# A change to a kernel

A Trainium2 kernel in raw Bass. Each change is traced through the code before it is run; then its result is given, and at the end why.

## The inputs

From the reference program:

~~~python
kernel_name = 'mk_gnn_resnorm_d2_gnn_r16_531f1e'
_drawn_inputs = setup_inputs
def setup_inputs(seed: int=0):
    np.random.seed(seed)
    _w = jnp.asarray
    def _rec_inputs():
        import jax
        import jax.numpy as jnp
        _gk = jax.random.key(seed)
        x = -0.000202 + 1 * jax.random.normal(jax.random.fold_in(_gk, 1), (6250, 64), jnp.float32)
        src = jax.random.randint(jax.random.fold_in(_gk, 2), (200000,), 0, 6250, jnp.int32)
        dst = jax.random.randint(jax.random.fold_in(_gk, 3), (200000,), 0, 6250, jnp.int32)
        _o = jnp.argsort(dst, stable=True)
        src = src[_o]
        dst = dst[_o]
        edge_attr3_2x64 = jax.random.uniform(jax.random.fold_in(_gk, 12), (200000, 2, 64), jnp.float32, 0.0, 1)
        return (x, src, dst, edge_attr3_2x64)
    x, src, dst, edge_attr3_2x64 = _rec_inputs()
    def _L0_gnn_setup():
        import jax, jax.numpy as jnp
        import numpy as np
        BETA = 0.2
        GAMMA = 0.95
        N_NODES = 6250
        N_EDGES = 100000
        D = 64
        key = jax.random.key(seed)
        k1, k2, k3, k4 = jax.random.split(key, 4)
        z = jax.random.normal(k1, (N_NODES, D), dtype=jnp.float32)
        e = jax.random.uniform(k2, (N_EDGES, 2, D), dtype=jnp.float32)
        src = jax.random.randint(k3, (N_EDGES,), 0, N_NODES, dtype=jnp.int64)
        dst = jax.random.randint(k4, (N_EDGES,), 0, N_NODES, dtype=jnp.int64)
        return {'z': z, 'e': e, 'src': src, 'dst': dst}
    _L0_gnn_all = _L0_gnn_setup()
    _L0_gnn_in = {k: v for k, v in _L0_gnn_all.items() if k in ()}
    del _L0_gnn_all
    def _L1_gnn_setup():
        import jax, jax.numpy as jnp
        import numpy as np
        N_NODES = 3125
        N_EDGES = 25000
        FEAT = 64
        HEADS = 4
        key = jax.random.key(seed)
        k = jax.random.split(key, 7)
        x = jax.random.normal(k[0], (N_NODES, FEAT), dtype=jnp.float32)
        edge_index = jax.random.randint(k[1], (2, N_EDGES), 0, N_NODES, dtype=jnp.int32)
        s = 1.0 / np.sqrt(FEAT)
        Wq = jax.random.normal(k[2], (HEADS, FEAT, FEAT), dtype=jnp.float32) * s
        Wk = jax.random.normal(k[3], (HEADS, FEAT, FEAT), dtype=jnp.float32) * s
        Wv = jax.random.normal(k[4], (HEADS, FEAT, FEAT), dtype=jnp.float32) * s
        Wout = jax.random.normal(k[5], (FEAT, FEAT), dtype=jnp.float32) * s
        return {'x': x, 'Wq': Wq, 'Wk': Wk, 'Wv': Wv, 'Wout': Wout, 'edge_index': edge_index}
    _L1_gnn_all = _L1_gnn_setup()
    _L1_gnn_in = {k: v for k, v in _L1_gnn_all.items() if k in ('Wq', 'Wk', 'Wv', 'Wout')}
    del _L1_gnn_all
    return {'x': x, 'src': src, 'dst': dst, 'edge_attr3_2x64': edge_attr3_2x64, 'L1_gnn_Wq': _L1_gnn_in['Wq'], 'L1_gnn_Wk': _L1_gnn_in['Wk'], 'L1_gnn_Wv': _L1_gnn_in['Wv'], 'L1_gnn_Wout': _L1_gnn_in['Wout']}
def setup_inputs(seed=0):
    import zlib
    import numpy as np
    out = dict(_drawn_inputs(seed))
    spreads = {}
    factors = {}
    for name, (base, spread) in spreads.items():
        noise = np.random.default_rng([zlib.crc32(name.encode()), seed]).standard_normal(out[name].shape)
        drawn = base * np.exp(spread * noise) if base else spread * noise
        out[name] = jnp.asarray(drawn.astype(out[name].dtype))
    for name, factor in factors.items():
        out[name] = (out[name] * factor).astype(out[name].dtype)
    return out
~~~

## The kernel

This version passes the check below. Parts that the changes do not touch are left out, as marked.

~~~python
from contextlib import ExitStack
import numpy as np
import concourse.bass as bass
from concourse import mybir
ALU = mybir.AluOpType
ACT = mybir.ActivationFunctionType
F32 = mybir.dt.float32
BF16 = mybir.dt.bfloat16
I32 = mybir.dt.int32
AX_X = mybir.AxisListType.X
P = 128
CPP = 4
CH = P * CPP
BETA, GAMMA = 0.2, 0.95
MASKED = -1.0e30
NO_MAX = 1.0e25
FMAX = 3.4028234663852886e38
def gnn_resnorm_kernel(nc, x, src, dst, edge, Wq, Wk, Wv, Wout, out):
    N, D = x.shape
    E = src.shape[0]
    H = Wq.shape[0]
    NB = -(-N // P)
    NPAD = NB * P
    GN = P // H // 2
    NG = NPAD // GN
    NW = NG // 2
    WPB = P // (2 * GN)
    HP = P // 2
    D2 = 2 * D
    EW = D2 + 1
    FULL = E // CH
    SJ = 2 * CPP
    SC = P * SJ
    NS = -(-E // SC)
    TAIL = (E - (NS - 1) * SC) // CPP
    S1 = 7
    UN = 28
    HEAD = UN
    RQ = 7
    W = 24
    QT = 32
    LANES = NB
    S2 = 8
    SB = 3
    U2 = 48
    H2 = 7
    NCH = FULL + 1
    NC = -(-NCH // S2) * S2
    NBL = NC // S2
    EPAD = NC * CH
    TP_ = NC // CPP
    assert NS % UN == 0 and UN % S1 == 0 and UN % (4 * RQ) == 0 and 0 < TAIL <= P and (E - (NS - 1) * SC) % CPP == 0 and NC % CPP == 0
    assert NS * SC == EPAD and 2 * TP_ == NS and (NCH - H2) % U2 == 0 and NBL > SB and E - FULL * CH > 0 and (E - FULL * CH) % CPP == 0 and 2 * W <= D and NS % 4 == 0
    UG = -(-NB // 4)
    LAST = N - (NB - 1) * P
    ctx = ExitStack()
    with ctx:
        def sb(name, shape, dt=F32):
            return ctx.enter_context(nc.sbuf_tensor(name, shape, dt))
        def pb(name):
            return ctx.enter_context(nc.psum_tensor(name, [P, 512], F32))
        def sem(name):
            return ctx.enter_context(nc.semaphore(name))
        dst_turned = nc.dram_tensor("dst_turned", [EPAD], F32, kind="Internal").ap()
        codes_dram = nc.dram_tensor("codes_dram", [3, EPAD + 4 * SC], BF16, kind="Internal").ap()
        x1_dram = nc.dram_tensor("x1_dram", [NPAD, D], F32, kind="Internal").ap()
        visits_dram = nc.dram_tensor("visits_dram", [7 * NC], I32, kind="Internal").ap()
        big = sb("big", [P, (NW + 1) * P])
        AN = NPAD + 2 * W
        acc = big[:, 0:2 * AN].rearrange("p (q n) -> p q n", q=2)
        t0 = 2 * AN
        e_sb = [big[:, t0 + k * SC:t0 + (k + 1) * SC].rearrange("p (h c e) -> p h c e", h=2, c=CPP) for k in range(S1)]
        RE = CPP * CH
        src_raw = big[0:TP_, t0:t0 + RE].bitcast(I32)
        lo_a = big[0:TP_, t0 + RE:t0 + 2 * RE].bitcast(I32)
        lo_b = big[0:TP_, t0 + 2 * RE:t0 + 3 * RE].bitcast(I32)
        src_hi = big[0:TP_, t0 + RE:t0 + 2 * RE]
        sums = big[:, t0:t0 + NB * EW]
        t1 = t0 + max(S1 * SC, NB * EW)
        dst_all = big[0:TP_, t1:t1 + RE]
        dst_low = big[0:TP_, t1 + RE:t1 + 2 * RE]
        tmp = big[:, t1:t1 + NB * D]
        U = big[0:D, :]
        assert t1 + 2 * RE <= (NW + 1) * P and 3 * RE <= S1 * SC
        x1 = sb("x1", [P, NB * D])
        x1v = x1[:, :].rearrange("p (b d) -> p b d", d=D)
        tmpv = tmp[:, :].rearrange("p (b d) -> p b d", d=D)
        stat = sb("stat", [P, 4 * NB])
        ident = sb("ident", [P, P])
# ... lines 90 to 94 left out
        words = sb("words", [TP_, 4 * CPP], I32)
        wv = sb("wv", [P, H, D])
        wo = sb("wo", [P, D])
        A = sb("A", [D, H, D])
        O = sb("O", [P, (NW + 1) * D])
        l_st = sb("l_st", [P, NW + 1])
        nm_st = sb("nm_st", [P, NW + 1])
        present = O[:, 0:AN]
# ... lines 103 to 109 left out
        HB = RE // 2
# ... lines 111 to 113 left out
        XS = sb("XS", [P, S2 * CPP * D])
# ... lines 115 to 117 left out
        dst_bs = sb("dst_bs", [P, 4 * CH], I32)
        dst_b = [big[D:96, k * S2 * CH:(k + 1) * S2 * CH] for k in range(SB)]
        idx2 = [dst_bs[:, 3 * CH + k * S2 * CPP:3 * CH + (k + 1) * S2 * CPP] for k in range(SB)]
        assert SB * S2 * CH <= t0 and SB * S2 * CPP <= CH
        dst_perm = big[0:TP_, t1 + RE:t1 + 2 * RE]
        XT = [sb(f"XT{k}", [96, CH]) for k in range(2)] + [dst_bs[0:96, 0:CH].bitcast(F32)]
        wq, wk, wqT, wkT = (XT[k][0:D, a:a + H * D].rearrange("f (h d) -> f h d", h=H) for k in range(2) for a in (0, H * D))
# ... lines 125 to 127 left out
        Pm = sb("Pm", [P, CH])
        PT = sb("PT", [P, CH])
        PmX = sb("PmX", [P, CH])
        PTX = PmX
# ... lines 132 to 145 left out
        HH = SJ * LANES // 2
# ... lines 147 to 156 left out
        part = dst_bs[:, 3 * CH:3 * CH + 7 * W].bitcast(F32)
        ones = sb("ones", [P, 1])
        TB = 4
        TG = -(-NB // TB)
        TW = TB * D
        OT = [XS[:, k * 2 * CH:(k + 1) * 2 * CH] for k in range(2)]
        agg = [Pm[:, k * TW:(k + 1) * TW] for k in range(2)]
        aggT = [PT[:, k * TW:(k + 1) * TW] for k in range(2)]
        eqm = PmX[:, 0:TW].bitcast(mybir.dt.uint32)
        sqr = [big[:, k * TW:(k + 1) * TW] for k in range(2)]
        psA, psS, psS1, psT, psV, psX, psM, psN = (
            pb(n) for n in ("psA", "psS", "psS1", "psT", "psV", "psX", "psM", "psN"))
# ... lines 169 to 175 left out
        psZ = (psV, psX)
        psG = (psM, psN)
        turn_banks = (psA, psS1, psV, psM)
        fold_banks = (psA, psS, psS1, psT)
        s_dstt, s_dsts, s_x, s_w, s_dall, s_sall, s_vst, s_vld, s_codes, s_coded = (
            sem(n) for n in ("dst_turned", "dst_stored", "x_loaded", "w_loaded", "dst_all_loaded", "src_all_loaded",
                             "visits_stored", "visits_loaded", "codes_made", "codes_stored"))
        s_const, s_init, dch, s_act = (sem(n) for n in ("constants", "initialised", "vector_chain", "act_stage"))
# ... lines 184 to 191 left out
            sem(n) for n in ("distances_done", "near_done", "lanes_done", "hi_hot_done", "picked_done", "zm_done", "hot_done",
                             "hz_done", "seg_done", "add_done", "deg_read", "deg_done", "deg_part", "deg_summed", "half_added"))
        s_max, s_pass, s_passd, s_passp, s_moved = (sem(n) for n in ("passes_known", "pass_over", "pass_summed", "pass_counted", "span_moved"))
        s_all1, s_fold, s_foldc, s_zero = (sem(n) for n in ("sums_complete", "folded", "fold_copied", "state_zeroed"))
        s_wT, s_wTc, s_A, s_Ac = (sem(n) for n in ("wT", "wT_copied", "A_done", "A_copied"))
        s_x1, s_x1d, s_xT, s_xTc, s_up, s_uc = (
            sem(n) for n in ("x1_ready", "x1_stored", "xT_done", "xT_copied", "U_done", "U_copied"))
        turn_steps = sem("turn_steps")
        ld2 = [sem(f"dst2_loaded{k}") for k in range(SB)]
        lx2 = [sem(f"idx2_loaded{k}") for k in range(SB)]
# ... lines 202 to 214 left out
        tail_v = edge[(NS - 1) * SC:E].rearrange("(p c) a d -> p c (a d)", c=CPP)
        def xs(slot, c):
            return XS[:, (slot * CPP + c) * D:(slot * CPP + c + 1) * D]
        def blocks(g):
            return min(TB, NB - TB * g)
        def banks(g):
            return sum(-(-blocks(k) // 2) for k in range(g + 1))
        block = ctx.enter_context(nc.Block())
        @block.sync
        def _(sp):
            LR = E - (TP_ - 1) * RE
            sp.wait_ge(s_init, 1)
            sp.dma_start(src_raw[0:TP_ - 1, :], src[0:(TP_ - 1) * RE].rearrange("(a b) -> a b", b=RE)).then_inc(s_sall, 16)
            sp.dma_start(src_raw[TP_ - 1:TP_, 0:LR], src[(TP_ - 1) * RE:E].rearrange("(a b) -> a b", b=LR)).then_inc(s_sall, 16)
            sp.dma_start(dst_raw[0:TP_ - 1, :], dst[0:(TP_ - 1) * RE].rearrange("(a b) -> a b", b=RE)).then_inc(s_dall, 16)
            sp.dma_start(dst_raw[TP_ - 1:TP_, 0:LR], dst[(TP_ - 1) * RE:E].rearrange("(a b) -> a b", b=LR)).then_inc(s_dall, 16)
            sp.wait_ge(s_x, 16)
# ... lines 232 to 294 left out
            def load_chunks(b):
                ids, n = idx2[b % SB].rearrange("p (k c) -> p k c", c=CPP), min(S2, FULL - b * S2)
                sp.dma_start(ids[:, 0:n, :], src[b * S2 * CH:(b * S2 + n) * CH].rearrange("(k p c) -> p k c", p=P, c=CPP)).then_inc(lx2[b % SB], 16)
                if b == NBL - 1:
                    sp.dma_start(ids[0:(E - FULL * CH) // CPP, n, :], src[FULL * CH:E].rearrange("(p c) -> p c", c=CPP)).then_inc(lx2[b % SB], 16)
                sp.dma_start(dst_b[b % SB], dst_turned[b * S2 * CH:(b + 1) * S2 * CH].rearrange("(a e) -> a e", a=1).broadcast_to([2 * GN, S2 * CH])).then_inc(ld2[b % SB], 16)
            sp.wait_ge(s_dstt, 1)
            sp.dma_start(dst_turned.rearrange("(p e) -> p e", e=RE), dst_perm).then_inc(s_dsts, 16)
            sp.wait_ge(s_dsts, 16)
            sp.wait_ge(s_foldc, -(-NB // 3))
            for b in range(SB):
                load_chunks(b)
            sp.wait_ge(s_x1, 1)
            sp.dma_start(x1_dram.rearrange("(b p) d -> p b d", p=P), x1v[:, :, :]).then_inc(s_x1d, 16)
            for b in range(SB, NBL):
                sp.wait_ge(upd, S2 * (b - SB + 1))
                load_chunks(b)
            for g in range(TG):
# ... lines 313 to 315 left out
                if full:
                    sp.dma_start(out[b0 * P:(b0 + full) * P, :].rearrange("(b p) d -> p b d", p=P), tmpv[:, b0:b0 + full, :]).then_inc(s_out, 16)
                if full < nb:
                    sp.dma_start(out[(NB - 1) * P:N, :], tmpv[0:LAST, NB - 1, :]).then_inc(s_out, 16)
            sp.wait_ge(s_out, 16 * (TG + (1 if blocks(TG - 1) > 1 else 0)))
        @block.gpsimd
        def _(pool):
# ... lines 323 to 359 left out
            def weighed(buf, z):
                return pool.tensor_tensor(buf[:, :, W:2 * W], buf[:, :, 0:W], z[:, :].unsqueeze(2).broadcast_to([P, SJ, W]), ALU.mult)
# ... lines 362 to 394 left out
                pool.wait_ge(deg_done, counted)
                pool.sem_inc(s_passp, 1)
            pool.sem_inc(s_all1, 1)
            pool.wait_ge(s_fold, -(-NB // 3))
            pool.memset(O[:, :], 0.0).then_inc(s_zero, 1)
            pool.wait_ge(s_x1d, 16)
            for c in range(NCH):
                b, k = c // S2, c % S2
                if k == 0:
                    pool.wait_ge(lx2[b % SB], 16 * (b // SB + 1) + (16 if b == NBL - 1 else 0))
                if c >= S2:
                    pool.wait_ge(upd, c - S2 + 1)
                for j in range(CPP):
                    pool.indirect_dma_start(xs(k, j), None, x1_dram,
                                            bass.IndirectOffsetOnAxis(ap=idx2[b % SB][:, k * CPP + j:k * CPP + j + 1], axis=0)).then_inc(xg[k], 16)
            for g in range(TG):
                if g == 0:
# ... lines 412 to 416 left out
        def _(dve):
            links = [0]
            def link(ins):
                links[0] += 1
                ins.then_inc(dch, 1)
                dve.wait_ge(dch, links[0])
# ... lines 423 to 433 left out
            def split(t, h=2):
                return t.rearrange("r (h p j) -> r h j p", h=2 * h, j=CPP)
            def lanes_first(t, h=2):
                return t.rearrange("r (h j p) -> r h j p", h=2 * h, j=CPP)
# ... lines 438 to 471 left out
            def col(k):
                return lohi_i[:, k * c4:(k + 1) * c4]
# ... lines 474 to 520 left out
            def rel_of(t):
                return rel[:, bass.ds(t, 1), :].rearrange("p s j -> p (s j)")
# ... lines 523 to 533 left out
            def sums_step(t, k):
                sums_of = not (isinstance(t, int) and t < 2)
                vv = dve.snap(tc, min_val=1)
                if sums_of and k % 2 == 0:
                    dve.load(lo_d, visits[0:1, bass.ds(t * 2 - 4, 4)])
                if sums_of:
                    la, lb = lows(k)
                dve.wait_ge(z_done, vv)
                dve.wait_ge(hi_done, vv)
                dve.tensor_tensor(picked[k % 2].rearrange("p (j w) -> p j w", j=SJ), psZ[k % 2][:, 0:SJ * LANES].rearrange("p (j w) -> p j w", j=SJ),
                                  hi_hot[k % 2].rearrange("p (w j) -> p j w", j=SJ), ALU.mult).then_inc(sel_done, 1)
                dve.wait_ge(seg_done, vv)
                dve.wait_ge(deg_read, vv)
                hots(hz[k % 2][:, :, 0:W], rel_of(t)).then_inc(hot_done, 1)
                dve.wait_ge(hot_done, vv)
                dve.tensor_reduce(zm[k % 4][:, :], picked[k % 2].rearrange("p (j w) -> p j w", j=SJ), AX_X, ALU.add).then_inc(zm_done, 1)
                if sums_of:
                    add_sums(la, psG[k % 2], 0).then_inc(half_added, 1)
                hi_hots(t + 1, (k + 1) % 2)
                if sums_of:
                    dve.wait_ge(half_added, vv)
                    add_sums(lb, psG[k % 2], 1).then_inc(add_done, 1)
                dve.reg_add(tc, tc, 1)
# ... lines 557 to 573 left out
            with dve.Fori(0, dve.value_load(fewest, min_val=1, max_val=300)):
# ... lines 575 to 589 left out
                dve.tensor_scalar(visits[0:1, 0:NC], visits[0:1, 0:NC], float(W), float(AN - W), ALU.add, ALU.min)
                dve.tensor_scalar(rel[:, :, :].rearrange("p s j -> p (s j)"), rel[:, :, :].rearrange("p s j -> p (s j)"), -float(W), None, ALU.add).then_inc(s_moved, 1)
                dve.wait_ge(s_moved, now)
                dve.sem_inc(s_pass, 1)
                dve.reg_add(over, over, 1)
            dve.sem_inc(s_all1, 1)
            dve.wait_ge(s_all1, 2)
            dve.memset(l_st[:, :], 0.0)
            dve.memset(nm_st[:, :], NO_MAX)
            for s, n in ((s_done, 2), (nm_kept, 3), (pv_done, 4), (nm_taken, 2), (cur_done, 2), (tp_done, 2), (exp_done, 3), (pt_done, 4),
                         (mask_done, 1), (u_done, 1), (x_upd, 1)):
                dve.sem_inc(s, n)
            dve.wait_ge(s_foldc, -(-NB // 3))
            accv = sums.rearrange("p (b e) -> p b e", e=EW)
            sum_q, sum_e, deg = accv[:, :, 0:D], accv[:, :, D:D2], accv[:, :, D2:EW]
            link(dve.tensor_scalar(sum_e, sum_e, 1e-6, None, ALU.add))
            dve.wait_ge(s_dsts, 16)
            link(dve.reciprocal(tmpv[:, :, :], sum_e))
            link(dve.tensor_tensor(tmpv[:, :, :], tmpv[:, :, :], sum_q, ALU.mult))
            link(dve.tensor_scalar(deg, deg, 0.5, None, ALU.is_gt))
            link(dve.tensor_scalar(tmp[:, :], tmp[:, :], 1.0 - BETA, None, ALU.mult))
            link(dve.scalar_tensor_tensor(out=tmp[:, :], in0=x1[:, :], scalar=BETA - 1.0, in1=tmp[:, :],
                                          op0=ALU.mult, op1=ALU.add))
            link(dve.tensor_tensor(tmpv[:, :, :], tmpv[:, :, :], deg.broadcast_to([P, NB, D]), ALU.mult))
            link(dve.scalar_tensor_tensor(out=x1[:, :], in0=x1[:, :], scalar=2.0, in1=tmp[:, :],
                                          op0=ALU.mult, op1=ALU.add))
            def layer_norm(o, n_act):
                s = stat[:, 0:NB]
                m = stat[:, NB:2 * NB]
                link(dve.tensor_reduce(s, x1v[:, :, :], AX_X, ALU.add))
                link(dve.tensor_scalar(m, s, 1.0 / D, None, ALU.mult))
                link(dve.tensor_tensor(x1v[:, :, :], x1v[:, :, :], m.unsqueeze(2).broadcast_to([P, NB, D]), ALU.subtract))
                link(dve.tensor_tensor(tmp[:, :], x1[:, :], x1[:, :], ALU.mult))
                link(dve.tensor_reduce(s, tmpv[:, :, :], AX_X, ALU.add))
                link(dve.tensor_scalar(m, s, 1.0 / D, 1e-5, ALU.mult, ALU.add))
                dve.sem_inc(s_act, 1)
                dve.wait_ge(s_act, n_act)
                link(dve.reciprocal(s, stat[:, 2 * NB:3 * NB]))
                return dve.tensor_tensor(o, x1v[:, :, :], s.unsqueeze(2).broadcast_to([P, NB, D]), ALU.mult)
            dve.memset(U[:, NW * P:(NW + 1) * P], 0.0)
            layer_norm(x1v[:, :, :], 2).then_inc(s_x1, 1)
            HALVES = (slice(0, HP), slice(HP, P))
            def mask(t, J, ids, s):
                dve.tensor_scalar(t[D:96, :], dst_b[J // S2 % SB][:, J % S2 * CH:(J % S2 + 1) * CH], ids, None, ALU.not_equal).then_inc(s, 1)
            def update(cols, al, rs, ps, done):
                for half, cw in zip(HALVES, cols):
                    ls = l_st[half, bass.ds(cw, 1)]
# ... lines 637 to 789 left out
        def _(act):
            act.wait_ge(s_wT, 1)
            act.copy(wqT[:, :, :].rearrange("d h f -> d (h f)"), psS[0:D, 0:H * D]).then_inc(s_wTc, 1)
            act.copy(wkT[:, :, :].rearrange("d h f -> d (h f)"), psT[0:D, 0:H * D]).then_inc(s_wTc, 1)
            act.wait_ge(s_A, 1)
            act.mul(A[:, :, :].rearrange("d h f -> d (h f)"), psX[0:D, 0:H * D], float(D) ** -0.5).then_inc(s_Ac, 1)
            act.wait_ge(s_hii, 1)
            act.copy(src_hi, hi_i).then_inc(s_hif, 1)
            def keep_columns(table, done, n):
                act.wait_ge(n, 1)
                tv = table.rearrange("p (r h) j -> p h j r", h=2)
                for b, ps in enumerate(turn_banks):
                    act.copy(tv[:, b // 2, 4 * (b % 2):4 * (b % 2) + 4, :],
                             ps[:, 0:4 * TP_].rearrange("p (j r) -> p j r", j=4)).then_inc(done, 1)
            keep_columns(hi_col[:, 0:NS, :], s_hic, s_hiT)
            keep_columns(rel, s_relc, s_relT)
# ... lines 806 to 811 left out
            def near_step(k):
                vv = act.snap(ac, min_val=1)
                if k % 2 == 0:
                    pair = act.snap(bc, min_val=1)
                    act.wait_ge(b_done, pair)
                    act.reg_add(bc, bc, 1)
                act.wait_ge(sel_done, vv)
                for h in range(2):
                    last = act.activation(near[k % 2][:, h * CH:(h + 1) * CH], psD[k % 2][h][:, :], ACT.Relu,
                                          bias=code_c[:, 3:4], scale=-1.0)
                last.then_inc(oh_done, 1)
                act.reg_add(ac, ac, 1)
            act.wait_ge(s_cw, 2)
            act.wait_ge(s_max, 1)
            with act.Fori(0, act.value_load(visits[0:1, 7 * NC:7 * NC + 1], min_val=1, max_val=300)):
# ... lines 827 to 831 left out
                            near_step(HEAD + k)
                act.reg_add(bc, bc, 1)
            act.copy(dst_perm.rearrange("r (k c p) -> r k c p", c=CPP, p=P), dst_all.rearrange("r (k p c) -> r k c p", c=CPP, p=P)).then_inc(s_dstt, 1)
            for g in range(-(-NB // 3)):
                nb = min(3, NB - 3 * g)
                act.wait_ge(s_fold, g + 1)
                act.copy(sums[:, 3 * g * EW:(3 * g + nb) * EW], fold_banks[g % 4][:, 0:nb * EW]).then_inc(s_foldc, 1)
            act.wait_ge(s_act, 1)
            act.activation(stat[:, 2 * NB:3 * NB], stat[:, NB:2 * NB], ACT.Sqrt).then_inc(s_act, 1)
            for g in range(UG):
                nb = min(4, NB - 4 * g)
                act.wait_ge(s_xT, g + 1)
                if g > 0:
                    act.wait_ge(s_up, 2 * g)
                act.copy(XT[0][0:D, 0:nb * P], psX[0:D, 0:nb * P]).then_inc(s_xTc, 1)
                for hp in range(2):
                    act.wait_ge(s_up, 2 * g + hp + 1)
                    ps = (psS, psT)[hp]
                    for h in range(2):
                        dstu = U[:, 4 * g * WPB * P:(4 * g + nb) * WPB * P].rearrange("f (w h n) -> f w h n", h=H, n=GN)[:, :, 2 * hp + h, :]
                        last = act.copy(dstu, ps[h * D:(h + 1) * D, 0:nb * P].rearrange("f (w n) -> f w n", n=GN))
                    last.then_inc(s_uc, 1)
            cc = act.alloc_register("chunk")
            col_r = [act.alloc_register(f"column{g}") for g in range(2)]
            group_r = [act.alloc_register(f"group{q}") for q in range(4)]
# ... lines 857 to 886 left out
            def attend(m, J):
# ... lines 888 to 906 left out
                if on(2):
                    act.wait_ge(tp_done, vv)
                    act.copy(PTs[a][:, :], psT[:, :]).then_inc(pt_done, 1)
                if not isinstance(m, int):
                    act.reg_add(cc, cc, 1)
            act.reg_mov(cc, H2 + 1)
            act.reg_mov(xv, 1)
            act.wait_ge(s_uc, 2 * UG)
            for m in range(H2):
                attend(m, m)
            with act.Fori(0, (NCH - H2) // U2) as i:
# ... lines 918 to 921 left out
            for g in range(TG + 3):
                for h in range(-(-blocks(g) // 2) if g < TG else 0):
                    n = min(2, blocks(g) - 2 * h) * 2 * P
                    act.wait_ge(s_ot, (banks(g - 1) if g > 0 else 0) + h + 1)
                    if g > 1:
                        act.wait_ge(s_ag, g - 1)
# ... lines 928 to 947 left out
        def _(pe):
# ... lines 949 to 1000 left out
            def sums_step(k, vv):
                loaded = pe.snap(edges_r, min_val=16)
                pe.wait_ge(hz_done, vv)
                pe.wait_ge(add_done, vv)
                pe.wait_ge(ld1[k % S1], loaded)
                sums_of(k % S1, hz[k % 2], psG[k % 2], seg_done)
                if k % S1 == S1 - 1:
                    pe.reg_add(edges_r, edges_r, 16)
# ... lines 1009 to 1014 left out
            def step(t, k):
                vv = pe.snap(pc, min_val=1)
                pe.wait_ge(oh_done, vv)
                pe.wait_ge(sel_done, vv)
                lanes(k)
                if not (isinstance(t, int) and t < 1):
                    sums_step(k - 1, vv)
                if k % 2 == 0:
                    u = (k + 2) // 2
                    nxt = pe.snap(vv + 1, min_val=1)
                    if u % 2 == 0:
                        rows_of(u // 2)
                    pe.wait_ge(oh_done, nxt)
                    distances(u // 2 % RQ, u % 2)
                pe.reg_add(pc, pc, 1)
# ... lines 1030 to 1035 left out
            with pe.Fori(0, pe.value_load(visits[0:1, 7 * NC:7 * NC + 1], min_val=1, max_val=300)):
# ... lines 1037 to 1043 left out
                            step(i * UN + (HEAD + k), HEAD + k)
                sums_step(NS - 1, pe.snap(pc, min_val=1))
            pe.wait_ge(s_all1, 2)
            for g in range(-(-NB // 3)):
                nb = min(3, NB - 3 * g)
                if g >= 4:
                    pe.wait_ge(s_foldc, g - 3)
                for b in range(nb):
                    n0 = (3 * g + b) * P
                    ps = fold_banks[g % 4][:, b * EW:(b + 1) * EW]
                    pe.matmul(ps[:, 0:D2], acc[:, 0, n0:n0 + P], ident[:, :], start=True, stop=False)
                    pe.matmul(ps[:, 0:D], acc[:, 1, n0:n0 + P], ident[:, D:D2], start=False, stop=True)
                    last = pe.matmul(ps[:, D2:EW], present[:, n0:n0 + P], ones[:, :], start=True, stop=True)
                last.then_inc(s_fold, 1)
            pe.wait_ge(s_x1, 1)
            pe.wait_ge(s_Ac, 1)
            for g in range(UG):
                nb = min(4, NB - 4 * g)
                if g > 0:
                    pe.wait_ge(s_xTc, g)
                for b in range(nb):
                    last = pe.transpose(psX[0:D, b * P:(b + 1) * P], x1v[:, 4 * g + b, :], ident[:, :])
                last.then_inc(s_xT, 1)
                pe.wait_ge(s_xTc, g + 1)
                for hp in range(2):
                    if g > 0:
                        pe.wait_ge(s_uc, 2 * g - 1 + hp)
                    pe.matmul((psS, psT)[hp][:, 0:nb * P], A[:, 2 * hp:2 * hp + 2, :].rearrange("f h d -> f (h d)"),
                              XT[0][0:D, 0:nb * P], start=True, stop=True).then_inc(s_up, 1)
            pe.wait_ge(s_uc, 2 * UG)
            cc = pe.alloc_register("chunk")
            xv = pe.alloc_register("further_visit")
            visits_r = [pe.alloc_register(f"visits{q}") for q in range(8)]
# ... lines 1077 to 1104 left out
            def attend(m, J, i):
                def on(lag):
                    return not isinstance(m, int) or 0 <= m - lag < NCH
                a = J % 2
                vv = m + 1 if isinstance(m, int) else pe.snap(cc, min_val=H2 + 1)
                if on(0) and J % 4 == 0:
                    pe.load(visits_r[J % 8:J % 8 + 4], visits[0:1, bass.ds(m + 5 * NC, 4)])
                if on(0):
                    pe.wait_ge(xg[J % S2], 16 * CPP * (J // S2 + 1) + (0 if i is None else i * (16 * CPP * U2 // S2)))
                    pe.sem_inc(turn_steps, 1)
                    turn_rows(J % S2, a)
                if on(4):
                    pe.wait_ge(pt_done, vv)
                    weigh((J - 4) % S2, PTs[a], psVc[a][:, 0:D], pv_done)
                if on(3):
                    pe.wait_ge(exp_done, vv)
                    turn_probs(Pms[1 - a], psT, tp_done)
                    further_visits(J - 3)
                if on(1):
                    pe.wait_ge(mask_done, vv)
                    pe.wait_ge(u_done, vv)
                    pe.matmul(psSc[1 - a][:, :], Ubuf[1 - a][:, :], XT[(J - 1) % 3][:, :], start=True, stop=True).then_inc(s_done, 1)
                if not isinstance(m, int):
                    pe.reg_add(cc, cc, 1)
# ... lines 1129 to 1173 left out
_INS = ["x", "src", "dst", "edge_attr3_2x64", "L1_gnn_Wq", "L1_gnn_Wk", "L1_gnn_Wv", "L1_gnn_Wout"]
def kernel(**inputs):
# ... lines 1176 to 1179 left out
    for name in _INS:
        a = np.ascontiguousarray(inputs[name])
        arrays[f"in_{name}"] = a
        args.append(nc.dram_tensor(f"in_{name}", a.shape, mybir.dt.from_np(a.dtype), kind="ExternalInput").ap())
    out = nc.dram_tensor("out", inputs["x"].shape, F32, kind="ExternalOutput").ap()
# ... lines 1185 to 1188 left out
~~~

## The check

Each version is built for the chip and then run in the instruction-level simulator with its race detector on. The run must end, and the outputs must be finite and agree with the reference within bounds. A version can fail by a data race, a semaphore race, a deadlock, NaN or inf, wrong values, a read of memory that it has not written, or a refusal by the build. The simulator fills memory that was never written with NaN and refuses most reads of bytes that still belong to an earlier tile.

## Change 1, to the kernel above

~~~diff
--- before.py
+++ after.py
@@ -52,6 +52,7 @@
     assert NS % UN == 0 and UN % S1 == 0 and UN % (4 * RQ) == 0 and 0 < TAIL <= P and (E - (NS - 1) * SC) % CPP == 0 and NC % CPP == 0
     assert NS * SC == EPAD and 2 * TP_ == NS and (NCH - H2) % U2 == 0 and NBL > SB and E - FULL * CH > 0 and (E - FULL * CH) % CPP == 0 and 2 * W <= D and NS % 4 == 0
     UG = -(-NB // 4)
+    assert NB % 4 == 1
     LAST = N - (NB - 1) * P
     ctx = ExitStack()
     with ctx:
@@ -67,21 +68,21 @@
         visits_dram = nc.dram_tensor("visits_dram", [7 * NC], I32, kind="Internal").ap()
         big = sb("big", [P, (NW + 1) * P])
         AN = NPAD + 2 * W
-        acc = big[:, 0:2 * AN].rearrange("p (q n) -> p q n", q=2)
-        t0 = 2 * AN
+        ta = (NW + 1) * P - 2 * AN
+        acc = big[:, ta:ta + 2 * AN].rearrange("p (q n) -> p q n", q=2)
+        t0 = 0
         e_sb = [big[:, t0 + k * SC:t0 + (k + 1) * SC].rearrange("p (h c e) -> p h c e", h=2, c=CPP) for k in range(S1)]
         RE = CPP * CH
         src_raw = big[0:TP_, t0:t0 + RE].bitcast(I32)
         lo_a = big[0:TP_, t0 + RE:t0 + 2 * RE].bitcast(I32)
         lo_b = big[0:TP_, t0 + 2 * RE:t0 + 3 * RE].bitcast(I32)
         src_hi = big[0:TP_, t0 + RE:t0 + 2 * RE]
-        sums = big[:, t0:t0 + NB * EW]
-        t1 = t0 + max(S1 * SC, NB * EW)
+        t1 = t0 + S1 * SC
         dst_all = big[0:TP_, t1:t1 + RE]
         dst_low = big[0:TP_, t1 + RE:t1 + 2 * RE]
         tmp = big[:, t1:t1 + NB * D]
         U = big[0:D, :]
-        assert t1 + 2 * RE <= (NW + 1) * P and 3 * RE <= S1 * SC
+        assert t1 + 2 * RE <= ta and 3 * RE <= S1 * SC and NB * D <= 2 * RE
         x1 = sb("x1", [P, NB * D])
         x1v = x1[:, :].rearrange("p (b d) -> p b d", d=D)
         tmpv = tmp[:, :].rearrange("p (b d) -> p b d", d=D)
@@ -95,7 +96,9 @@
         words = sb("words", [TP_, 4 * CPP], I32)
         wv = sb("wv", [P, H, D])
         wo = sb("wo", [P, D])
-        A = sb("A", [D, H, D])
+        A = sb("A", [P, H, D])
+        present_w = sb("present_w", [P, NB])
+        eps = sb("eps", [P, 1])
         O = sb("O", [P, (NW + 1) * D])
         l_st = sb("l_st", [P, NW + 1])
         nm_st = sb("nm_st", [P, NW + 1])
@@ -118,7 +121,7 @@
         dst_bs = sb("dst_bs", [P, 4 * CH], I32)
         dst_b = [big[D:96, k * S2 * CH:(k + 1) * S2 * CH] for k in range(SB)]
         idx2 = [dst_bs[:, 3 * CH + k * S2 * CPP:3 * CH + (k + 1) * S2 * CPP] for k in range(SB)]
-        assert SB * S2 * CH <= t0 and SB * S2 * CPP <= CH
+        assert SB * S2 * CH <= ta and SB * S2 * CPP <= CH
         dst_perm = big[0:TP_, t1 + RE:t1 + 2 * RE]
         XT = [sb(f"XT{k}", [96, CH]) for k in range(2)] + [dst_bs[0:96, 0:CH].bitcast(F32)]
         wq, wk, wqT, wkT = (XT[k][0:D, a:a + H * D].rearrange("f (h d) -> f h d", h=H) for k in range(2) for a in (0, H * D))
@@ -157,8 +160,14 @@
         part = dst_bs[:, 3 * CH:3 * CH + 7 * W].bitcast(F32)
         ones = sb("ones", [P, 1])
         TB = 4
+        GW = 4 * D
         TG = -(-NB // TB)
         TW = TB * D
+        sum_e = [XS[:, k * GW:(k + 1) * GW] for k in range(2)]
+        ratio = [XS[:, (2 + k) * GW:(3 + k) * GW] for k in range(3)]
+        sum_q = [XS[:, (5 + k) * GW:(6 + k) * GW] for k in range(3)]
+        sq1 = [Pm[:, k * GW:(k + 1) * GW] for k in range(2)]
+        xt1 = [PT[:, k * GW:(k + 1) * GW] for k in range(2)]
         OT = [XS[:, k * 2 * CH:(k + 1) * 2 * CH] for k in range(2)]
         agg = [Pm[:, k * TW:(k + 1) * TW] for k in range(2)]
         aggT = [PT[:, k * TW:(k + 1) * TW] for k in range(2)]
@@ -176,7 +185,8 @@
         psZ = (psV, psX)
         psG = (psM, psN)
         turn_banks = (psA, psS1, psV, psM)
-        fold_banks = (psA, psS, psS1, psT)
+        fold_a, fold_b = (psA, psS1), (psS, psT)
+        u_turn, u_banks = (psX, psN), ((psV, psM), (psS1, psT))
         s_dstt, s_dsts, s_x, s_w, s_dall, s_sall, s_vst, s_vld, s_codes, s_coded = (
             sem(n) for n in ("dst_turned", "dst_stored", "x_loaded", "w_loaded", "dst_all_loaded", "src_all_loaded",
                              "visits_stored", "visits_loaded", "codes_made", "codes_stored"))
@@ -192,10 +202,13 @@
             sem(n) for n in ("distances_done", "near_done", "lanes_done", "hi_hot_done", "picked_done", "zm_done", "hot_done",
                              "hz_done", "seg_done", "add_done", "deg_read", "deg_done", "deg_part", "deg_summed", "half_added"))
         s_max, s_pass, s_passd, s_passp, s_moved = (sem(n) for n in ("passes_known", "pass_over", "pass_summed", "pass_counted", "span_moved"))
-        s_all1, s_fold, s_foldc, s_zero = (sem(n) for n in ("sums_complete", "folded", "fold_copied", "state_zeroed"))
+        s_all1, s_fold, s_zero = (sem(n) for n in ("sums_complete", "folded", "state_zeroed"))
+        g_e, g_q, g_ratio, g_prod, g_diff, g_mid, g_sq, g_var, g_dev, g_inv = (
+            sem(n) for n in ("group_e_kept", "group_q_kept", "group_ratio", "group_product", "group_difference", "group_centred",
+                             "group_squared", "group_variance", "group_deviation", "group_inverse"))
         s_wT, s_wTc, s_A, s_Ac = (sem(n) for n in ("wT", "wT_copied", "A_done", "A_copied"))
-        s_x1, s_x1d, s_xT, s_xTc, s_up, s_uc = (
-            sem(n) for n in ("x1_ready", "x1_stored", "xT_done", "xT_copied", "U_done", "U_copied"))
+        s_eps, s_x1, s_x1d, s_xT, s_xTc, s_up, s_uc, s_ud = (
+            sem(n) for n in ("eps_set", "x1_ready", "x1_stored", "xT_done", "xT_copied", "U_done", "U_copied", "U_copied_dve"))
         turn_steps = sem("turn_steps")
         ld2 = [sem(f"dst2_loaded{k}") for k in range(SB)]
         lx2 = [sem(f"idx2_loaded{k}") for k in range(SB)]
@@ -215,6 +228,23 @@
         tail_v = edge[(NS - 1) * SC:E].rearrange("(p c) a d -> p c (a d)", c=CPP)
         def xs(slot, c):
             return XS[:, (slot * CPP + c) * D:(slot * CPP + c + 1) * D]
+        def four(g):
+            return slice(4 * g, min(4 * g + 4, NB))
+        def wide_of(g):
+            return 4 * g, min(4, NB - 4 * g)
+        def copy_U(copy, u, i):
+            n = len(range(4 * u + i, min(4 * u + 4, NB), 2))
+            ps = u_banks[u % 2][i]
+            for hp in range(2):
+                for h in range(2):
+                    src_ = ps[h * D:(h + 1) * D, hp * 2 * P:hp * 2 * P + n * P]
+                    if n == 2:
+                        to = U[:, 4 * u * WPB * P:(4 * u + 4) * WPB * P].rearrange("f (j i w h n) -> f i j w h n", j=2, i=2, h=H, n=GN)
+                        last = copy(to[:, i, :, :, 2 * hp + h, :], src_.rearrange("f (j w n) -> f j w n", j=2, n=GN))
+                    else:
+                        to = U[:, (4 * u + i) * WPB * P:(4 * u + i + 1) * WPB * P].rearrange("f (w h n) -> f w h n", h=H, n=GN)
+                        last = copy(to[:, :, 2 * hp + h, :], src_.rearrange("f (w n) -> f w n", n=GN))
+            return last
         def blocks(g):
             return min(TB, NB - TB * g)
         def banks(g):
@@ -301,11 +331,13 @@
             sp.wait_ge(s_dstt, 1)
             sp.dma_start(dst_turned.rearrange("(p e) -> p e", e=RE), dst_perm).then_inc(s_dsts, 16)
             sp.wait_ge(s_dsts, 16)
-            sp.wait_ge(s_foldc, -(-NB // 3))
+            sp.wait_ge(s_all1, 2)
             for b in range(SB):
                 load_chunks(b)
-            sp.wait_ge(s_x1, 1)
-            sp.dma_start(x1_dram.rearrange("(b p) d -> p b d", p=P), x1v[:, :, :]).then_inc(s_x1d, 16)
+            for g in range(UG):
+                b0, nb = wide_of(g)
+                sp.wait_ge(s_x1, g + 1)
+                sp.dma_start(x1_dram[b0 * P:(b0 + nb) * P, :].rearrange("(b p) d -> p b d", p=P), x1v[:, b0:b0 + nb, :]).then_inc(s_x1d, 16)
             for b in range(SB, NBL):
                 sp.wait_ge(upd, S2 * (b - SB + 1))
                 load_chunks(b)
@@ -395,9 +427,33 @@
                 pool.wait_ge(deg_done, counted)
                 pool.sem_inc(s_passp, 1)
             pool.sem_inc(s_all1, 1)
-            pool.wait_ge(s_fold, -(-NB // 3))
-            pool.memset(O[:, :], 0.0).then_inc(s_zero, 1)
-            pool.wait_ge(s_x1d, 16)
+            pool.wait_ge(s_all1, 2)
+            pool.memset(O[:, NPAD:(NW + 1) * D], 0.0)
+            def towards(g):
+                b0, nb = wide_of(g)
+                n = nb * D
+                r, x_ = ratio[g % 3][:, 0:n], x1[:, b0 * D:b0 * D + n]
+                pool.wait_ge(g_q, g + 1)
+                last = pool.memset(O[:, b0 * P:(b0 + nb) * P], 0.0)
+                if g == UG - 1:
+                    last.then_inc(s_zero, 1)
+                pool.tensor_tensor(r, r, sum_q[g % 3][:, 0:n], ALU.mult).then_inc(g_prod, 1)
+                pool.wait_ge(g_prod, g + 1)
+                pool.tensor_tensor(r, r, x_, ALU.subtract).then_inc(g_diff, 1)
+                pool.wait_ge(g_diff, g + 1)
+                r3 = r.rearrange("p (b d) -> p b d", d=D)
+                pool.tensor_tensor(r3, r3, present_w[:, b0:b0 + nb].unsqueeze(2).broadcast_to([P, nb, D]), ALU.mult).then_inc(g_ratio, 1)
+            def normalise(g):
+                b0, nb = wide_of(g)
+                x_ = x1v[:, b0:b0 + nb, :]
+                pool.wait_ge(g_inv, g + 1)
+                pool.tensor_tensor(x_, x_, stat[:, 3 * NB + b0:3 * NB + b0 + nb].unsqueeze(2).broadcast_to([P, nb, D]), ALU.mult).then_inc(s_x1, 1)
+            for g in range(UG + 4):
+                if 0 <= g - 4:
+                    normalise(g - 4)
+                if g < UG:
+                    towards(g)
+            pool.wait_ge(s_x1d, 16 * UG)
             for c in range(NCH):
                 b, k = c // S2, c % S2
                 if k == 0:
@@ -599,35 +655,51 @@
             for s, n in ((s_done, 2), (nm_kept, 3), (pv_done, 4), (nm_taken, 2), (cur_done, 2), (tp_done, 2), (exp_done, 3), (pt_done, 4),
                          (mask_done, 1), (u_done, 1), (x_upd, 1)):
                 dve.sem_inc(s, n)
-            dve.wait_ge(s_foldc, -(-NB // 3))
-            accv = sums.rearrange("p (b e) -> p b e", e=EW)
-            sum_q, sum_e, deg = accv[:, :, 0:D], accv[:, :, D:D2], accv[:, :, D2:EW]
-            link(dve.tensor_scalar(sum_e, sum_e, 1e-6, None, ALU.add))
+            link(dve.memset(eps[:, :], 1e-6))
+            def take_sums(g):
+                b0, nb = wide_of(g)
+                n = nb * D
+                dve.wait_ge(g_e, g + 1)
+                dve.reciprocal(ratio[g % 3][:, 0:n], sum_e[g % 2][:, 0:n])
+                dve.tensor_tensor(sum_q[g % 3][:, 0:n].rearrange("p (b d) -> p b d", d=D),
+                                  fold_a[g % 2][:, 0:nb * P].rearrange("p (b e) -> p b e", e=P)[:, :, 0:D],
+                                  sum_q[g % 3][:, 0:n].rearrange("p (b d) -> p b d", d=D), ALU.add)
+                dve.tensor_scalar(present_w[:, b0:b0 + nb], fold_b[g % 2][:, GW:GW + nb], 0.5, 1.0 - BETA, ALU.is_gt, ALU.mult).then_inc(g_q, 1)
+            def centre_first(g):
+                b0, nb = wide_of(g)
+                x_, xv_ = x1[:, b0 * D:(b0 + nb) * D], x1v[:, b0:b0 + nb, :]
+                s_, m_ = stat[:, b0:b0 + nb], stat[:, NB + b0:NB + b0 + nb]
+                dve.wait_ge(g_ratio, g + 1)
+                link(dve.scalar_tensor_tensor(out=x_, in0=x_, scalar=2.0, in1=ratio[g % 3][:, 0:nb * D], op0=ALU.mult, op1=ALU.add))
+                link(dve.tensor_reduce(s_, xv_, AX_X, ALU.add))
+                link(dve.tensor_scalar(m_, s_, 1.0 / D, None, ALU.mult))
+                dve.tensor_tensor(xv_, xv_, m_.unsqueeze(2).broadcast_to([P, nb, D]), ALU.subtract).then_inc(g_mid, 1)
+            def spread_first(g):
+                b0, nb = wide_of(g)
+                s_, m_ = stat[:, b0:b0 + nb], stat[:, NB + b0:NB + b0 + nb]
+                dve.wait_ge(g_sq, g + 1)
+                link(dve.tensor_reduce(s_, sq1[g % 2][:, 0:nb * D].rearrange("p (b d) -> p b d", d=D), AX_X, ALU.add))
+                dve.tensor_scalar(m_, s_, 1.0 / D, 1e-5, ALU.mult, ALU.add).then_inc(g_var, 1)
+            def invert_first(g):
+                b0, nb = wide_of(g)
+                dve.wait_ge(g_dev, g + 1)
+                dve.reciprocal(stat[:, 3 * NB + b0:3 * NB + b0 + nb], stat[:, 2 * NB + b0:2 * NB + b0 + nb]).then_inc(g_inv, 1)
+            dve.sem_inc(s_eps, 1)
+            for g in range(UG + 3):
+                if g < UG:
+                    take_sums(g)
+                if 0 <= g - 1 < UG:
+                    centre_first(g - 1)
+                if 0 <= g - 2 < UG:
+                    spread_first(g - 2)
+                if 0 <= g - 3:
+                    invert_first(g - 3)
+            link(dve.memset(U[:, NW * P:(NW + 1) * P], 0.0))
             dve.wait_ge(s_dsts, 16)
-            link(dve.reciprocal(tmpv[:, :, :], sum_e))
-            link(dve.tensor_tensor(tmpv[:, :, :], tmpv[:, :, :], sum_q, ALU.mult))
-            link(dve.tensor_scalar(deg, deg, 0.5, None, ALU.is_gt))
-            link(dve.tensor_scalar(tmp[:, :], tmp[:, :], 1.0 - BETA, None, ALU.mult))
-            link(dve.scalar_tensor_tensor(out=tmp[:, :], in0=x1[:, :], scalar=BETA - 1.0, in1=tmp[:, :],
-                                          op0=ALU.mult, op1=ALU.add))
-            link(dve.tensor_tensor(tmpv[:, :, :], tmpv[:, :, :], deg.broadcast_to([P, NB, D]), ALU.mult))
-            link(dve.scalar_tensor_tensor(out=x1[:, :], in0=x1[:, :], scalar=2.0, in1=tmp[:, :],
-                                          op0=ALU.mult, op1=ALU.add))
-            def layer_norm(o, n_act):
-                s = stat[:, 0:NB]
-                m = stat[:, NB:2 * NB]
-                link(dve.tensor_reduce(s, x1v[:, :, :], AX_X, ALU.add))
-                link(dve.tensor_scalar(m, s, 1.0 / D, None, ALU.mult))
-                link(dve.tensor_tensor(x1v[:, :, :], x1v[:, :, :], m.unsqueeze(2).broadcast_to([P, NB, D]), ALU.subtract))
-                link(dve.tensor_tensor(tmp[:, :], x1[:, :], x1[:, :], ALU.mult))
-                link(dve.tensor_reduce(s, tmpv[:, :, :], AX_X, ALU.add))
-                link(dve.tensor_scalar(m, s, 1.0 / D, 1e-5, ALU.mult, ALU.add))
-                dve.sem_inc(s_act, 1)
-                dve.wait_ge(s_act, n_act)
-                link(dve.reciprocal(s, stat[:, 2 * NB:3 * NB]))
-                return dve.tensor_tensor(o, x1v[:, :, :], s.unsqueeze(2).broadcast_to([P, NB, D]), ALU.mult)
-            dve.memset(U[:, NW * P:(NW + 1) * P], 0.0)
-            layer_norm(x1v[:, :, :], 2).then_inc(s_x1, 1)
+            for u in range(UG):
+                if wide_of(u)[1] > 1:
+                    dve.wait_ge(s_up, u + 1)
+                    copy_U(dve.tensor_copy, u, 1).then_inc(s_ud, 1)
             HALVES = (slice(0, HP), slice(HP, P))
             def mask(t, J, ids, s):
                 dve.tensor_scalar(t[D:96, :], dst_b[J // S2 % SB][:, J % S2 * CH:(J % S2 + 1) * CH], ids, None, ALU.not_equal).then_inc(s, 1)
@@ -792,7 +864,8 @@
             act.copy(wqT[:, :, :].rearrange("d h f -> d (h f)"), psS[0:D, 0:H * D]).then_inc(s_wTc, 1)
             act.copy(wkT[:, :, :].rearrange("d h f -> d (h f)"), psT[0:D, 0:H * D]).then_inc(s_wTc, 1)
             act.wait_ge(s_A, 1)
-            act.mul(A[:, :, :].rearrange("d h f -> d (h f)"), psX[0:D, 0:H * D], float(D) ** -0.5).then_inc(s_Ac, 1)
+            act.mul(A[0:D, :, :].rearrange("d h f -> d (h f)"), psX[0:D, 0:H * D], float(D) ** -0.5)
+            act.mul(A[D:P, :, :].rearrange("d h f -> d (h f)"), psX[0:D, 0:H * D], float(D) ** -0.5).then_inc(s_Ac, 1)
             act.wait_ge(s_hii, 1)
             act.copy(src_hi, hi_i).then_inc(s_hif, 1)
             def keep_columns(table, done, n):
@@ -832,25 +905,43 @@
                             near_step(HEAD + k)
                 act.reg_add(bc, bc, 1)
             act.copy(dst_perm.rearrange("r (k c p) -> r k c p", c=CPP, p=P), dst_all.rearrange("r (k p c) -> r k c p", c=CPP, p=P)).then_inc(s_dstt, 1)
-            for g in range(-(-NB // 3)):
-                nb = min(3, NB - 3 * g)
-                act.wait_ge(s_fold, g + 1)
-                act.copy(sums[:, 3 * g * EW:(3 * g + nb) * EW], fold_banks[g % 4][:, 0:nb * EW]).then_inc(s_foldc, 1)
-            act.wait_ge(s_act, 1)
-            act.activation(stat[:, 2 * NB:3 * NB], stat[:, NB:2 * NB], ACT.Sqrt).then_inc(s_act, 1)
-            for g in range(UG):
-                nb = min(4, NB - 4 * g)
-                act.wait_ge(s_xT, g + 1)
-                if g > 0:
-                    act.wait_ge(s_up, 2 * g)
-                act.copy(XT[0][0:D, 0:nb * P], psX[0:D, 0:nb * P]).then_inc(s_xTc, 1)
-                for hp in range(2):
-                    act.wait_ge(s_up, 2 * g + hp + 1)
-                    ps = (psS, psT)[hp]
-                    for h in range(2):
-                        dstu = U[:, 4 * g * WPB * P:(4 * g + nb) * WPB * P].rearrange("f (w h n) -> f w h n", h=H, n=GN)[:, :, 2 * hp + h, :]
-                        last = act.copy(dstu, ps[h * D:(h + 1) * D, 0:nb * P].rearrange("f (w n) -> f w n", n=GN))
-                    last.then_inc(s_uc, 1)
+            act.wait_ge(s_eps, 1)
+            for g in range(UG + 3):
+                if g < UG:
+                    nb = wide_of(g)[1]
+                    act.wait_ge(s_fold, g + 1)
+                    if g > 1:
+                        act.wait_ge(g_q, g - 1)
+                    if g > 2:
+                        act.wait_ge(g_prod, g - 2)
+                    act.copy(sum_q[g % 3][:, 0:nb * D], fold_b[g % 2][:, 0:nb * D])
+                    act.activation(sum_e[g % 2][:, 0:nb * D].rearrange("p (b d) -> p b d", d=D),
+                                   fold_a[g % 2][:, 0:nb * P].rearrange("p (b e) -> p b e", e=P)[:, :, D:P],
+                                   ACT.Identity, bias=eps[:, :]).then_inc(g_e, 1)
+                if 0 <= g - 2 < UG:
+                    b0, nb = wide_of(g - 2)
+                    act.wait_ge(g_mid, g - 1)
+                    if g > 3:
+                        act.wait_ge(g_var, g - 3)
+                    act.activation(sq1[(g - 2) % 2][:, 0:nb * D], x1[:, b0 * D:(b0 + nb) * D], ACT.Square).then_inc(g_sq, 1)
+                if 0 <= g - 3:
+                    b0, nb = wide_of(g - 3)
+                    act.wait_ge(g_var, g - 2)
+                    act.activation(stat[:, 2 * NB + b0:2 * NB + b0 + nb], stat[:, NB + b0:NB + b0 + nb], ACT.Sqrt).then_inc(g_dev, 1)
+            def keep_turned(u):
+                nb = wide_of(u)[1]
+                rows_, n = (P, nb // 2 * P) if nb > 1 else (D, P)
+                act.wait_ge(s_xT, u + 1)
+                if u > 1:
+                    act.wait_ge(s_up, u - 1)
+                act.copy(xt1[u % 2][0:rows_, 0:n], u_turn[u % 2][0:rows_, 0:n]).then_inc(s_xTc, 1)
+            act.wait_ge(s_dsts, 16)
+            keep_turned(0)
+            for u in range(UG):
+                if u + 1 < UG:
+                    keep_turned(u + 1)
+                act.wait_ge(s_up, u + 1)
+                copy_U(act.copy, u, 0).then_inc(s_uc, 1)
             cc = act.alloc_register("chunk")
             col_r = [act.alloc_register(f"column{g}") for g in range(2)]
             group_r = [act.alloc_register(f"group{q}") for q in range(4)]
@@ -911,7 +1002,9 @@
                     act.reg_add(cc, cc, 1)
             act.reg_mov(cc, H2 + 1)
             act.reg_mov(xv, 1)
-            act.wait_ge(s_uc, 2 * UG)
+            act.wait_ge(s_uc, UG)
+            act.wait_ge(s_ud, NB // 4)
+            act.wait_ge(s_zero, 1)
             for m in range(H2):
                 attend(m, m)
             with act.Fori(0, (NCH - H2) // U2) as i:
@@ -1044,33 +1137,48 @@
                             step(i * UN + (HEAD + k), HEAD + k)
                 sums_step(NS - 1, pe.snap(pc, min_val=1))
             pe.wait_ge(s_all1, 2)
-            for g in range(-(-NB // 3)):
-                nb = min(3, NB - 3 * g)
-                if g >= 4:
-                    pe.wait_ge(s_foldc, g - 3)
+            for g in range(UG):
+                b0, nb = wide_of(g)
+                if g > 1:
+                    pe.wait_ge(g_q, g - 1)
                 for b in range(nb):
-                    n0 = (3 * g + b) * P
-                    ps = fold_banks[g % 4][:, b * EW:(b + 1) * EW]
-                    pe.matmul(ps[:, 0:D2], acc[:, 0, n0:n0 + P], ident[:, :], start=True, stop=False)
-                    pe.matmul(ps[:, 0:D], acc[:, 1, n0:n0 + P], ident[:, D:D2], start=False, stop=True)
-                    last = pe.matmul(ps[:, D2:EW], present[:, n0:n0 + P], ones[:, :], start=True, stop=True)
+                    n0 = (b0 + b) * P
+                    pe.transpose(fold_a[g % 2][:, b * P:(b + 1) * P], acc[:, 0, n0:n0 + P], ident[:, :])
+                    pe.matmul(fold_b[g % 2][:, b * D:(b + 1) * D], acc[:, 1, n0:n0 + P], ident[:, D:D2], start=True, stop=True)
+                    last = pe.matmul(fold_b[g % 2][:, GW + b:GW + b + 1], present[:, n0:n0 + P], ones[:, :], start=True, stop=True)
                 last.then_inc(s_fold, 1)
-            pe.wait_ge(s_x1, 1)
+            def turn_nodes(u):
+                b0, nb = wide_of(u)
+                pe.wait_ge(s_x1, u + 1)
+                if u > 1:
+                    pe.wait_ge(s_xTc, u - 1)
+                for j in range(-(-nb // 2)):
+                    w = min(2, nb - 2 * j) * D
+                    last = pe.transpose(u_turn[u % 2][0:w, j * P:(j + 1) * P], x1[:, (b0 + 2 * j) * D:(b0 + 2 * j) * D + w], ident[:, :])
+                last.then_inc(s_xT, 1)
+            def through_A(u):
+                nb = wide_of(u)[1]
+                pe.wait_ge(s_xTc, u + 1)
+                if u == 1:
+                    pe.wait_ge(g_q, UG)
+                if u > 1:
+                    pe.wait_ge(s_uc, u - 1)
+                    pe.wait_ge(s_ud, u - 1)
+                for hp in range(2):
+                    for i in range(min(2, nb)):
+                        n = -(-nb // 2) * P
+                        r = slice(i * D, (i + 1) * D)
+                        last = pe.matmul(u_banks[u % 2][i][:, hp * 2 * P:hp * 2 * P + n], A[r, 2 * hp:2 * hp + 2, :].rearrange("f h d -> f (h d)"),
+                                         xt1[u % 2][r, 0:n], start=True, stop=True)
+                last.then_inc(s_up, 1)
             pe.wait_ge(s_Ac, 1)
-            for g in range(UG):
-                nb = min(4, NB - 4 * g)
-                if g > 0:
-                    pe.wait_ge(s_xTc, g)
-                for b in range(nb):
-                    last = pe.transpose(psX[0:D, b * P:(b + 1) * P], x1v[:, 4 * g + b, :], ident[:, :])
-                last.then_inc(s_xT, 1)
-                pe.wait_ge(s_xTc, g + 1)
-                for hp in range(2):
-                    if g > 0:
-                        pe.wait_ge(s_uc, 2 * g - 1 + hp)
-                    pe.matmul((psS, psT)[hp][:, 0:nb * P], A[:, 2 * hp:2 * hp + 2, :].rearrange("f h d -> f (h d)"),
-                              XT[0][0:D, 0:nb * P], start=True, stop=True).then_inc(s_up, 1)
-            pe.wait_ge(s_uc, 2 * UG)
+            turn_nodes(0)
+            for u in range(UG):
+                if u + 1 < UG:
+                    turn_nodes(u + 1)
+                through_A(u)
+            pe.wait_ge(s_uc, UG)
+            pe.wait_ge(s_ud, NB // 4)
             cc = pe.alloc_register("chunk")
             xv = pe.alloc_register("further_visit")
             visits_r = [pe.alloc_register(f"visits{q}") for q in range(8)]
~~~

### Trace

1. Hunks in diff order.
   - An assert on `NB % 4`.
   - `acc` moves to the end of `big` (`ta`); the `t0`/`t1` regions move to column 0; `sums` goes.
   - `A` grows to P rows; `present_w` and `eps` are new.
   - The `dst_b` bound is now against `ta`.
   - `sum_e`, `ratio`, `sum_q` alias XS; `sq1` aliases Pm; `xt1` aliases PT.
   - Fold banks are regrouped and `u_turn`/`u_banks` added.
   - Semaphores `g_*`, `s_eps`, `s_ud` are new; `s_foldc` goes.
   - Helpers `wide_of`, `copy_U`.
   - SP waits `s_all1` and stores x1 per group.
   - Pool zeroes O by pieces and does `towards`/`normalise`.
   - DVE, ACT and PE get pipelined norm, turn and U stages.

2. Sizes. NB=49, NPAD=6272, AN=6320, NW=196, `big` has 25216 columns, UG=13. `ta`=25216−12640=12576. `t1`=7168, and `t1+2*RE`=11264 ≤ 12576. `NB*D`=3136 ≤ 4096. `SB*S2*CH`=12288 ≤ 12576. 49%4=1. Every assert holds. New SBUF is `present_w` (196 B) and `eps` (4 B) per partition; `A` already reserved its bytes on every partition. The total cannot be formed from the printed lines.

3. `dst_b` (rows 64–95, columns 0–12287) now lies over `e_sb`, `dst_all` and `dst_perm`. Can a load land too early? SP first passes `s_dstt`, then `s_dsts` at 16, so the ACT copy and the store are over; then `sp.wait_ge(s_all1, 2)`. DVE's half of that follows its last `add_sums`, which consumes PE's segment sums, so PE's reads of `e_sb` precede it (`last_sums` is partly left out). `acc` starts at 12576, beyond the last `dst_b` column.

4. U covers rows 0–63 of all columns, `acc` included. ACT writes U only after its group loop, which waited `s_fold` up to 13. DVE's memset of columns 25088–25215 now sits inside `acc`, but comes after `take_sums(12)`, whose `g_e` 13 follows `s_fold` 13. Both engines wait `s_dsts` before copying over `dst_perm`. Rows are disjoint from `dst_b`. At the end `tmp` (7168–10303) overlaps `dst_b`; `sqr` already overlapped slot 0, which holds the last batch 48. `finish_rows` is partly left out, so nothing is charged there.

5. Fold arithmetic. The transpose gives both halves of `acc[:,0]`; `fold_b` gets `acc[:,1]` rows 64–127 through `ident[:, D:D2]`. `sum_q` = copy of `fold_b` + `fold_a[..0:D]`, and `sum_e` = other half + 1e-6. Then (ratio − x)·0.8·present + 2x, equal to the removed formula. Several `start=True` writes share `fold_b`; the Trainium skill's PSUM page says such a start clears bits, not data, and none of these groups accumulates, so the earlier columns stand.

6. Fold banks. For g=2 PE waits `g_q` 1, i.e. group 0 read by DVE, and `g_e` had ordered ACT's reads before that. For g=12 it waits 11, group 10. ACT on g+1 and DVE on g use opposite banks. No collision arises.

7. XS slots: 2+3+3 pieces of 256 = 2048 columns, all of XS. `sum_e[g%2]` is rewritten after `g_q` g−1 (reciprocal of g−2 over). `sum_q[g%3]` is rewritten after `g_prod` g−2 (product of g−3 over). `ratio[g%3]` is rewritten by DVE after its own `centre_first(g-3)`, linked. The gathers into XS wait `s_x1d` 16·13, which is the sum of all 13 stores, so sharing one semaphore is harmless.

8. Do several producers hang on one increment? `reciprocal`, `tensor_tensor`, then `tensor_scalar(...).then_inc(g_q)`: the page on PSUM in the Trainium skill calls the VectorE and ScalarE queues strict FIFO, and the increment fires on completion of the last. ACT's `sum_q` copy before `g_e` is the same form. RAW on one engine is covered by `link`, or by a `g_*` round trip (Pool waits `g_prod` and `g_diff` between its in-place steps).

9. Norm hazards. ACT's Square waits `g_mid` g−1 for group g−2, and `g_var` g−3 before reusing `sq1`. The Pool write to x1 waits `g_inv`, which follows `g_dev`, `g_var`, `g_sq`, so the Square has read. `stat` is 4·NB wide: sum, variance, deviation and inverse each have their own quarter.

10. Can these loops deadlock? DVE trip g needs `g_e` g+1 (ACT trip g), `g_ratio` g (Pool trip g−1), `g_sq` g−1 and `g_dev` g−2 (ACT trip g). ACT trip g needs `g_mid` g−1 and `g_var` g−2, both from DVE trip g−1, and a fold needing `g_q` g−1 from trip g−2. Pool trip g needs `g_inv` g−3 from DVE trip g−1, then `g_q` g+1. At the tail, DVE's trip 15 inverts group 12, ACT's trip 15 takes its root, Pool's trip 16 normalises it. No cycle.

11. O zeroing. `present` is read by PE only up to column 6272; the first memset starts at `NPAD`=6272. Piece g waits `g_q` g+1, after PE's reads of that piece. `s_zero` sits on the last, and ACT now waits it. Whether other names alias the upper part of O is on left-out lines.

12. Turn. `turn_nodes(u)` puts pairs of blocks on rows 0–63 and 64–127 of psX/psN; reuse waits `s_xTc` u−1. `keep_turned` takes 128×256, and 64×128 for u=12. `xt1` reuse waits `s_up` u−1. `A[D:P]` is written before `s_Ac`. The i=0 and i=1 matmuls are different row tiles; the skill's PSUM page forbids those one bank together, and `u_banks[u % 2][i]` gives each its own.

13. U banks. u=0 uses psV/psM, last read before `s_all1`. u=1 uses psS1/psT, and waits `g_q` 13. u≥2 waits `s_uc` and `s_ud` u−1; for u=12 that is 11. `s_ud` ends at 12 = `NB // 4`, the value awaited. ACT reads bank i=0 and DVE i=1, never the same bank. PE issues `turn_nodes(u+1)` before `through_A(u)`, matching ACT's `keep_turned(u+1)` before `s_up` u+1, so neither stalls the other.

14. `copy_U` shapes: 2048 columns as j=2, i=2, w=8, h=4, n=16; the source of 256 is j=2, w=8, n=16. Block 4u+2j+i agrees with the transposed layout. u=12 takes the one-block branch, columns 24576–25087, leaving the memset's 25088 onward. ACT and DVE columns interleave without sharing bytes.

15. Weighing: no fault follows from the printed lines. The riskiest new access is the early `dst_b` load over the edge buffers, closed by `sp.wait_ge(s_all1, 2)` together with `s_dsts`. Left-out aliases in `big` and O keep some doubt. The forecast is that the version passes.

Verdict before the run: it passes the check (chance of passing: 80 in 100).

### Result

The version passed the check. It also gave the right result on a Trainium2 chip.

## Why change 1 passed

A near version failed with a data race:

~~~text
RaceCondition: Single-core race (core 0)
WRITE(O) without proper synchronization with prior op READ(O) which is DVE instruction #1240, but this WRITE is only synchronized with DVE instructions through #1238.
Prior Instruction I-10930 : DVE TensorTensor out=[dt.bfloat16@PmX_set:[[1024, 128], [1, 392]]] in=[dt.bfloat16@dst_bs_set+2048:[[4096, 128], [1, 392]], dt.bfloat16@O_set:R[DVE_tmp_10939][[25216, 128], [0, 49], [1, 8]]] op=AluOpType.is_equal  update:S[hi_hot_done]++1
Current Instruction I-3212 :  PL Memset out=[dt.float32@O_set+6272:[[12608, 128], [1, 6336]]] mode=Const constant=0 
~~~

From that version to this one:

~~~diff
--- before.py
+++ after.py
@@ -428,4 +428,5 @@
                 pool.sem_inc(s_passp, 1)
             pool.sem_inc(s_all1, 1)
+            pool.wait_ge(s_all1, 2)
             pool.memset(O[:, NPAD:(NW + 1) * D], 0.0)
             def towards(g):
~~~

The easiest place to break is Pool's first clear of O, `pool.memset(O[:, NPAD:(NW + 1) * D], 0.0)`. It no longer waits for any fold, where the old code waited for all folds.

Columns from NPAD=6272 on lie past what PE's folds read of `present`. In the near version's message, however, DVE instruction #1240 reads a bf16 table inside O at a register offset and updates `hi_hot_done`. That is likely the compare in `hi_hots`, whose body is left out. Pool's own `pool.sem_inc(s_all1, 1)` does not show that DVE is finished; the message finds Pool synchronised only through #1238.

The line that differs, `pool.wait_ge(s_all1, 2)`, also demands DVE's increment. That increment comes once, after the pass loop, and in the printed lines every pass waits at `dve.wait_ge(s_moved, now)`, which the `tensor_scalar` on `rel`, a DVE instruction issued after the pass's steps, satisfies on completion. By the Trainium skill's PSUM page the VectorE queue is strict FIFO, so the table read is over.

The later pieces each wait `g_q`, which DVE raises after that same point. The old kernel was protected by `pool.wait_ge(s_fold, -(-NB // 3))`, since PE folds only after `s_all1` reaches 2.

The deciding rule, that a write must be ordered after an earlier read of the same bytes, comes from the message; the ordering comes from the code.

The trace in hindsight. Step 11 came nearest to the deciding place: it saw the early memset at 6272 and stopped at "Whether other names alias the upper part of O is on left-out lines". The message shows that such a reader exists, and `pool.wait_ge(s_all1, 2)`, printed in the change, orders it; no step quotes that line for Pool. Step 15 named the `dst_b` load as the riskiest access instead. The recounted sizes, trips and semaphore values agree with the code. Steps 3, 4 and 11 leaned on left-out lines (`last_sums`, `finish_rows`, aliases in O); the passing check and the right result on the chip settle those doubts for this version.

To carry over. When a buffer is cleared earlier than before, look for every reader under other names or dtypes in the phase just ended, and check that the clearing engine is ordered after each reader's last read, directly or through another engine's increment, not only after its own work.
